# A change to a kernel

A Trainium2 kernel in Tile. Each change is traced through the code before it is run; then its result is given, and at the end why.

## The inputs

From the reference program:

~~~python
kernel_name = 'mk_gps_d4_gnn_r16_6a2144'
~~~

The reference program's inputs, by name, type and shape:

~~~text
x: float32 [3125, 256]
src: int32 [100000]
dst: int32 [100000]
edge_type_7: int32 [100000]
edge_weight: float32 [100000]
edge_weight1: float32 [100000, 1]
L0_gnn_W_src: float32 [256, 256]
L0_gnn_b_src: float32 [256]
L0_gnn_W_dst: float32 [256, 256]
L0_gnn_b_dst: float32 [256]
L0_gnn_attn: float32 [256]
L0_mix_w_qkv: float32 [256, 768]
L0_mix_b_qkv: float32 [768]
L0_mix_kln_g: float32 [32]
L0_mix_kln_b: float32 [32]
L0_mix_vln_g: float32 [32]
L0_mix_vln_b: float32 [32]
L0_mix_w1: float32 [256, 256]
L0_mix_b1: float32 [256]
L0_mix_w2: float32 [256, 256]
L0_mix_b2: float32 [256]
L0_ffn_sW1: float32 [256, 256]
L0_ffn_sb1: float32 [256]
L0_ffn_sW2: float32 [256, 128]
L0_ffn_sb2: float32 [128]
L0_ffn_sW3: float32 [128, 256]
L0_ffn_sb3: float32 [256]
L0_ffn_eW1: float32 [4, 256, 128]
L0_ffn_eb1: float32 [4, 128]
L0_ffn_eW2: float32 [4, 128, 64]
L0_ffn_eb2: float32 [4, 64]
L0_ffn_eW3: float32 [4, 64, 256]
L0_ffn_eb3: float32 [4, 256]
L0_ffn_gW: float32 [256, 4]
L0_ffn_gb: float32 [4]
L1_gnn_weights: float32 [1792, 256]
L1_mix_kln_weight: float32 [8, 1, 32]
L1_mix_kln_bias: float32 [8, 1, 32]
L1_mix_vln_weight: float32 [8, 1, 32]
L1_mix_vln_bias: float32 [8, 1, 32]
L1_ffn_Wr: float32 [256, 8]
L1_ffn_br: float32 [8]
L1_ffn_W1: float32 [8, 256, 512]
L1_ffn_b1: float32 [8, 512]
L1_ffn_W2: float32 [8, 512, 256]
L1_ffn_b2: float32 [8, 256]
L1_ffn_gamma: float32 [256]
L1_ffn_beta: float32 [256]
L2_gnn_W: float32 [256, 256]
L2_gnn_bias: float32 [256]
L2_gnn_gamma: float32 [256]
L2_gnn_beta: float32 [256]
L2_mix_Wqkv: float32 [768, 256]
L2_mix_ln1_g: float32 [256]
L2_mix_ln1_b: float32 [256]
L2_mix_W1: float32 [256, 256]
L2_mix_b1: float32 [256]
L2_mix_W2: float32 [256, 256]
L2_mix_b2: float32 [256]
L2_mix_ln2_g: float32 [256]
L2_mix_ln2_b: float32 [256]
L2_ffn_Wr: float32 [256, 8]
L2_ffn_br: float32 [8]
L2_ffn_ln_g: float32 [8, 256]
L2_ffn_ln_b: float32 [8, 256]
L2_ffn_W1: float32 [8, 256, 1024]
L2_ffn_b1: float32 [8, 1024]
L2_ffn_W2: float32 [8, 1024, 256]
L2_ffn_b2: float32 [8, 256]
L3_gnn_W: float32 [256, 256]
L3_gnn_att_src: float32 [4, 64]
L3_gnn_att_dst: float32 [4, 64]
L3_gnn_We: float32 [1, 256]
L3_gnn_att_edge: float32 [4, 64]
L3_gnn_bias: float32 [256]
L3_gnn_gamma: float32 [256]
L3_gnn_beta: float32 [256]
L3_mix_Wqkv: float32 [256, 768]
L3_mix_Wproj: float32 [256, 256]
L3_mix_bproj: float32 [256]
L3_mix_ln_g: float32 [256]
L3_mix_ln_b: float32 [256]
L3_mix_Wg1: float32 [256, 64]
L3_mix_bg1: float32 [64]
L3_mix_Wg2: float32 [64, 256]
L3_mix_bg2: float32 [256]
L3_ffn_Wr: float32 [256, 8]
L3_ffn_br: float32 [8]
L3_ffn_W1: float32 [8, 256, 256]
L3_ffn_b1: float32 [8, 256]
L3_ffn_g1: float32 [8, 256]
L3_ffn_be1: float32 [8, 256]
L3_ffn_m1: float32 [8, 256]
L3_ffn_v1: float32 [8, 256]
L3_ffn_W2: float32 [8, 256, 256]
L3_ffn_b2: float32 [8, 256]
L3_ffn_g2: float32 [8, 256]
L3_ffn_be2: float32 [8, 256]
L3_ffn_m2: float32 [8, 256]
L3_ffn_v2: float32 [8, 256]
L3_ffn_Wo: float32 [8, 256, 256]
L3_ffn_bo: float32 [8, 256]
~~~

## The kernel

This version passes the check below. Parts that the changes do not touch are left out, as marked.

~~~python
from contextlib import ExitStack
import concourse.bass as bass
import concourse.tile as tile
from concourse import mybir
from concourse._compat import with_exitstack
F32 = mybir.dt.float32
BF16 = mybir.dt.bfloat16
I32 = mybir.dt.int32
AF = mybir.ActivationFunctionType
ALU = mybir.AluOpType
AX = mybir.AxisListType
PSUM = bass.MemoryType.PSUM
DRAM = bass.MemoryType.DRAM
N = 3125
D = 256
E = 100000
BS = 125
NB = N // BS
P = 128
# ... lines 20 to 25 left out
W = NSLOT
# ... lines 27 to 63 left out
def drip(k, ins, amount):
    if k.drip is not None:
        k.drip(ins, amount)
# ... lines 67 to 94 left out
        ps = k.mm.tile([P, 512], F32, name="mm")
# ... lines 96 to 140 left out
            pk = k.agg.tile([P, 4, P], F32, name="agg")
# ... lines 142 to 155 left out
        st = nc.gpsimd.indirect_dma_start(
            out=rec_d, out_offset=bass.IndirectOffsetOnAxis(ap=pos_i[:, c:c + 1], axis=0),
            in_=recs[:, c, :], in_offset=None)
        tc.declare_no_dep(st.ins, group=key, reason="each edge has a place of its own")
# ... lines 160 to 204 left out
    nc.vector.tensor_scalar(s.off, blk, float(D), None, op0=ALU.mult)
# ... lines 206 to 217 left out
def segment_total(k, pool, s, x, H, op, out):
    nc = k.nc
    ident = 0.0 if op == "sum" else -BIG
    o0, o1 = (ALU.mult, ALU.add) if op == "sum" else (ALU.add, ALU.max)
# ... lines 222 to 276 left out
def prepare_edges(k, keep):
# ... lines 278 to 323 left out
    with k.tc.tile_pool(name="lists", bufs=1) as pool:
        for o, rec in ((d, rec_d), (s, rec_s)):
# ... lines 326 to 346 left out
            o.idx = own.tile([P, W], I32, name=o.name + "_idx")
            nc.vector.tensor_copy(o.idx, fc)
            recf = recx.bitcast(F32)
            if o is d:
                for n, i in (("ew", 2), ("ew1", 3)):
# ... lines 352 to 354 left out
            else:
# ... lines 356 to 370 left out
                for n in ("idx", "lo", "off", "w"):
# ... lines 372 to 390 left out
def load_bcast(k, pool, ap, rows, name):
    m = ap.shape[0]
    t = pool.tile([rows, m], F32, name=name)
    k.nc.sync.dma_start(t, bass.AP(tensor=ap.tensor, offset=ap.offset, ap=[[0, rows], [1, m]]))
# ... lines 395 to 403 left out
    st = pool.tile([BS, nb, 6], F32, name="ln_st")
# ... lines 405 to 413 left out
def layer_norm(k, pool, dst, src, nb=NB, eps=1e-5, g=None, b=None):
# ... lines 415 to 419 left out
    if g is not None:
        nc.vector.tensor_tensor(dst, dst, g[:, None, :].to_broadcast([BS, nb, D]), op=ALU.mult)
        nc.vector.tensor_tensor(dst, dst, b[:, None, :].to_broadcast([BS, nb, D]), op=ALU.add)
def transposed(k, dst, src, nb=NB, g=None, b=None):
    nc = k.nc
    for b0 in range(0, nb, 4):
        n = min(4, nb - b0)
        for c in range(2):
# ... lines 428 to 432 left out
            if g is None:
# ... lines 434 to 438 left out
    ps = psum(k)
# ... lines 440 to 444 left out
def mm_n(k, xt, n0, w, extra=()):
    ps = psum(k)
    C, m = w.shape[1], w.shape[2]
    pairs = [(xt[:, c, n0:n0 + BS], w[:, c, :]) for c in range(C)] + list(extra)
    for i, (a, b) in enumerate(pairs):
# ... lines 450 to 456 left out
        return k.nc.scalar.activation(out, ps, AF.Relu, bias=bias)
    return k.nc.vector.tensor_scalar(out, ps, bias, 0.0, op0=ALU.add, op1=ALU.max)
# ... lines 459 to 469 left out
def top2(k, pool, p, R, B, E):
# ... lines 471 to 474 left out
    for i in range(2):
# ... lines 476 to 487 left out
        got.append((o, v))
    return got
def combine(k, pool, got, w1, w2, R, B, E):
    nc = k.nc
    (o1, _), (o2, _) = got
    w = pool.tile([R, B, E], F32, name="gate_w")
    nc.vector.tensor_tensor(w, o1, bc(w1[:, :, None], [R, B, E]), op=ALU.mult)
# ... lines 495 to 508 left out
    ps = psum(k)
# ... lines 510 to 517 left out
def gate_t(k, w, E):
    wt = k.big.tile([E, N], F32, name="gate_t", tag="A")
# ... lines 520 to 537 left out
def gather(k, out, table, idx):
    k.nc.gpsimd.indirect_dma_start(out=out, out_offset=None, in_=table,
                                   in_offset=bass.IndirectOffsetOnAxis(ap=idx, axis=0))
def aggregate(k, gp, s, table, w, acc):
# ... lines 542 to 544 left out
    for g in range(s.ng):
        ps = k.agg.tile([P, 512], F32, name="agg")
        for j in range(GS):
            sl = g * GS + j
            G = gp.tile([P, D], F32, name="rows", bufs=6)
            gather(k, G, table, s.idx[:, sl:sl + 1])
            S = gp.tile([P, BS], F32, name="hot", bufs=4)
            nc.vector.tensor_scalar(S, k.iota[:, :BS], s.lo[:, sl:sl + 1], w[:, sl:sl + 1],
                                    op0=ALU.is_equal, op1=ALU.mult)
            nc.tensor.matmul(ps[:BS, :D], S, G, start=j == 0, stop=j == GS - 1)
# ... lines 555 to 560 left out
def accumulate(k, s, g, acc, ps, before):
    nc = k.nc
    d = acc[:, bass.ds(block_offset(k, nc.vector, s, g, before), D)]
    before.append(nc.vector.tensor_tensor(d, d, ps, op=ALU.add))
def rows_out(k, dram, b, tile_ap):
    k.nc.sync.dma_start(dram[b * BS:(b + 1) * BS, :], tile_ap)
def layer0(k):
    nc, tc, I = k.nc, k.tc, k.ins
    d = k.d
    with tc.tile_pool(name="l0g", bufs=1) as gp:
        a = gp.tile([P, W], F32, name="edge_a")
        xn, xt = k.fresh_norm(gp)
        el_d = k.dpool.tile([N, D], F32, name="el_d")
        er = k.big.tile([BS, NB * D], F32, name="A")
        with tc.tile_pool(name="l0e", bufs=1) as ep:
            wsd = ep.tile([P, 2, 512], F32, name="wsd")
            bsd = ep.tile([1, 512], F32, name="bsd")
            for i, n in enumerate(("src", "dst")):
# ... lines 579 to 583 left out
            for b in range(NB):
# ... lines 585 to 587 left out
                rows_out(k, el_d, b, el)
                nc.vector.tensor_copy(er[:, b * D:(b + 1) * D], ps[:, D:])
            attention0(k, gp, ep, el_d, er, attn, a)
        acc = k.big.tile([BS, NB * D], F32, name="A")
        with tc.tile_pool(name="l0m", bufs=1) as mp:
            aggregate(k, gp, d, el_d, a, acc)
# ... lines 594 to 596 left out
def attention0(k, gp, ep, el_d, er, attn, a):
# ... lines 598 to 601 left out
    for g in range(d.ng):
        r = block_offset(k, nc.tensor, d, g, prods)
        for j in range(GS):
            sl = g * GS + j
            G = gp.tile([P, D], F32, name="rows", bufs=6)
            gather(k, G, el_d, d.idx[:, sl:sl + 1])
            S = gp.tile([P, BS], F32, name="hot", bufs=4)
            nc.vector.tensor_scalar(S, k.iota[:, :BS], d.lo[:, sl:sl + 1], None,
                                    op0=ALU.is_equal)
            pt = k.tp.tile([P, 512], F32, name="tp")
            nc.tensor.transpose(pt[:BS, :P], S, k.ident)
            ST = ep.tile([BS, P], F32, name="hot_t", bufs=2)
            nc.scalar.copy(ST, pt[:BS, :P])
            pe = k.agg.tile([P, 512], F32, name="agg")
            mm = nc.tensor.matmul(pe[:, :D], ST, er[:, bass.ds(r, D)], start=True, stop=True)
            t = ep.tile([P, D], F32, name="msg", bufs=2)
            nc.vector.tensor_tensor(t, pe[:, :D], G, op=ALU.add)
# ... lines 619 to 622 left out
        prods.append(mm)
# ... lines 624 to 642 left out
def kv_blocks(k, mp, pkv, mask, scale):
    out = []
    for m in range(2):
        t = mp.tile([P, P], F32, name=f"bd{m}")
        k.nc.vector.scalar_tensor_tensor(t, pkv[m][:, :P], scale, mask, op0=ALU.mult,
                                         op1=ALU.mult)
        out.append(t)
    return out
def mix0(k, mp, xn, xt):
# ... lines 652 to 655 left out
    for c in range(2):
        rows = wqkv[c * P:(c + 1) * P, :]
        for t, dst in ((0, wq[:, c, :]), (1, wkv[:, c, :D]), (2, wkv[:, c, D:])):
            nc.sync.dma_start(dst.rearrange("p (h d) -> p h d", d=32), head_view(rows, t))
# ... lines 660 to 665 left out
        ps = psum(k)
# ... lines 667 to 670 left out
    for i, n in enumerate(("kln_g", "vln_g", "kln_b", "vln_b")):
# ... lines 672 to 680 left out
    for b0 in range(0, NB, 2):
        n = min(2, NB - b0)
        G = n * 16
# ... lines 684 to 690 left out
        center_heads(k, mp, v, m[:, :G], G)
        r = mp.tile([BS, 32], F32, name="kv_r", bufs=2)
        var_heads(k, mp, v, r[:, :G], G)
        nc.vector.tensor_scalar(r[:, :G], r[:, :G], 1.0 / 32, 1e-5, op0=ALU.mult, op1=ALU.add)
        nc.scalar.activation(r[:, :G], r[:, :G], AF.Sqrt)
        nc.vector.reciprocal(r[:, :G], r[:, :G])
        nc.vector.tensor_tensor(v, v, bc(r[:, :G, None], [BS, G, 32]), op=ALU.mult)
# ... lines 698 to 706 left out
    for n0, nn in NT:
# ... lines 708 to 710 left out
        for m in range(2):
            drip(k, nc.scalar.activation(q[:, m, :nn], mm_t(k, wq, m * P, P, xt, n0, nn),
                                         AF.Identity, bias=bq[:, m:m + 1]), 2.0)
        for m in range(2):
            ps = psum(k)
            nc.tensor.matmul(ps[:, :nn], bd[m], q[:, m, :nn], start=True, stop=True)
            drip(k, nc.vector.tensor_tensor(ret[:, m, :nn], ps[:, :nn], xt[:, m, n0:n0 + nn],
                                            op=ALU.add), 1.0)
        for f in range(2):
            drip(k, nc.scalar.activation(h[:, f, :nn], mm_t(k, w1, f * P, P, ret, 0, nn), AF.Gelu,
                                         bias=b1[:, f:f + 1]), 2.0)
        for j in range(nn // BS):
            b = n0 // BS + j
            ps = mm_n(k, h, j * BS, w2, [bias_row(k, b2)])
            drip(k, add_to_x(k, mp, b, ps, None if xn is None else xn[:, b, :]), 2.0)
def add_to_x(k, mp, b, ps, other):
    nc = k.nc
    r = nc.vector.tensor_tensor(k.x[:, b, :], k.x[:, b, :], ps, op=ALU.add)
    if other is not None:
        nc.vector.tensor_tensor(k.x[:, b, :], k.x[:, b, :], other, op=ALU.add)
    return r
def center_heads(k, mp, v, m, G):
# ... lines 733 to 735 left out
    nc.vector.tensor_tensor(v, v, bc(m[:, :, None], [BS, G, 32]), op=ALU.subtract)
def var_heads(k, mp, v, r, G):
    sq = mp.tile([BS, 32, 32], F32, name="kv_sq", bufs=2)
    k.nc.scalar.activation(sq[:, :G, :], v, AF.Square)
    k.nc.vector.tensor_reduce(r, sq[:, :G, :], AX.X, ALU.add)
def ffn0(k):
    nc, tc, I = k.nc, k.tc, k.ins
    E = 4
    with tc.tile_pool(name="f0", bufs=1) as fp:
# ... lines 745 to 769 left out
        for n0, nn in NT:
            h1 = fp.tile([P, 2, 500], F32, name="h1", bufs=2)
            h2 = fp.tile([P, 1, 500], F32, name="h2", bufs=2)
            for f in range(2):
                drip(k, relu(k, h1[:, f, :nn], mm_t(k, sw1, f * P, P, xt, n0, nn),
                             sb1[:, f:f + 1]), 2.0)
            drip(k, relu(k, h2[:, 0, :nn], mm_t(k, sw2, 0, P, h1, 0, nn), sb2[:, 0:1]), 2.0)
            g2 = fp.tile([64, E, 500], F32, name="g2", bufs=2)
            for e in range(E):
                g1 = fp.tile([P, 1, 500], F32, name="g1", bufs=2)
                drip(k, relu(k, g1[:, 0, :nn], mm_t(k, ew1[e], 0, P, xt, n0, nn),
                             eb1[:, e:e + 1]), 2.0)
                drip(k, relu(k, g2[:, e, :nn], mm_t(k, ew2[e], 0, 64, g1, 0, nn),
                             eb2[:, e:e + 1]), 1.0)
            for j in range(nn // BS):
                b = n0 // BS + j
# ... lines 786 to 798 stand in the diff
    T = 7
    with tc.tile_pool(name="l1g", bufs=1) as gp:
        for n in ("idx", "lo", "off", "w"):
            setattr(s, n, fetch(k, gp, s, n))
# ... lines 803 to 820 left out
        acc = k.big.tile([BS, NB * D], F32, name="A")
# ... lines 822 to 826 left out
def mix1(k, mp, xn, xt):
# ... lines 828 to 832 left out
    for b0 in range(0, NB, 2):
        n = min(2, NB - b0)
        G = n * 8
# ... lines 836 to 839 left out
        nc.vector.tensor_reduce(m[:, :G], xv, AX.X, ALU.add)
        nc.vector.tensor_scalar(m[:, :G], m[:, :G], 1.0 / 32, None, op0=ALU.mult)
        nc.vector.tensor_tensor(v, xv, bc(m[:, :G, None], [BS, G, 32]), op=ALU.subtract)
        r = mp.tile([BS, 32], F32, name="kv_r", bufs=2)
        var_heads(k, mp, v, r[:, :G], G)
        nc.vector.tensor_scalar(r[:, :G], r[:, :G], 1.0 / 31, None, op0=ALU.mult)
        nc.scalar.activation(r[:, :G], r[:, :G], AF.Sqrt)
        nc.vector.tensor_scalar(r[:, :G], r[:, :G], 1e-5, None, op0=ALU.add)
        nc.vector.reciprocal(r[:, :G], r[:, :G])
        nc.vector.tensor_tensor(v, v, bc(r[:, :G, None], [BS, G, 32]), op=ALU.mult)
        kv = mp.tile([BS, 2, 2, D], F32, name="kv", bufs=2)
        for i, t in enumerate("kv"):
# ... lines 852 to 863 left out
        ps = psum(k)
# ... lines 865 to 868 left out
def ffn1(k):
    nc, tc, I = k.nc, k.tc, k.ins
    E, F, FT = 8, 512, 4
    cap = -(-N * 5 // (4 * E))
    with tc.tile_pool(name="f1", bufs=1) as fp:
# ... lines 874 to 881 left out
        ps = psum(k)
# ... lines 883 to 901 left out
        for i in range(2):
# ... lines 903 to 906 left out
            rows = fp.tile([P, 1 + 2 + FT], F32, name="rowsf")
            nc.vector.tensor_copy(rows[:, 0:1], ex)
            for c in range(2 + FT):
                size, off = (D, c) if c < 2 else (F, c - 2)
                nc.vector.tensor_scalar(rows[:, 1 + c:2 + c], ex, float(size), float(off * P),
                                        op0=ALU.mult, op1=ALU.add)
                nc.vector.tensor_tensor(rows[:, 1 + c:2 + c], rows[:, 1 + c:2 + c], k.part,
                                        op=ALU.add)
            ri = fp.tile([P, 1 + 2 + FT], I32, name=f"rowsi{i}")
            nc.vector.tensor_copy(ri, rows)
            a = fp.tile([P, 2, F], F32, name=f"w1_{i}")
            for c in range(2):
                gather(k, a[:, c, :], w1r, ri[:, 1 + c:2 + c])
            b = fp.tile([P, FT, D], F32, name=f"w2_{i}")
            b1t = fp.tile([P, FT], F32, name=f"b1_{i}")
            for c in range(FT):
                gather(k, b[:, c, :], w2r, ri[:, 3 + c:4 + c])
                gather(k, b1t[:, c:c + 1], b1r, ri[:, 3 + c:4 + c])
            b2t = fp.tile([P, D], F32, name="b2t")
            gather(k, b2t, I["L1_ffn_b2"], ri[:, 0:1])
# ... lines 927 to 931 left out
            w1.append(a)
            w2.append(b)
            b1.append(b1t)
# ... lines 935 to 951 left out
def layer2(k):
    nc, tc, I = k.nc, k.tc, k.ins
    d = k.d
    with tc.tile_pool(name="l2g", bufs=1) as gp:
# ... lines 956 to 961 left out
        with tc.tile_pool(name="l2e", bufs=1) as ep:
            ew = fetch(k, ep, d, "ew")
            to_col(k, ewc, ew)
            tot = ep.tile([P, 1, W], F32, name="edge_t")
            segment_total(k, ep, d, ew[:, None, :], 1, "sum", tot)
            deg_d = k.dpool.tile([P * W, 1], F32, name="deg_d")
            nc.sync.dma_start(deg_d.rearrange("(p f) o -> p (f o)", p=P), tot[:, 0, :])
            for b in range(NB):
                gather(k, deg[:, b:b + 1], deg_d, d.selfpos[:, b:b + 1])
# ... lines 971 to 978 left out
        h_d = k.dpool.tile([N, D], F32, name="h_d")
        for b in range(NB):
            ps = mm_n(k, xt, b * BS, w)
            h = gp.tile([BS, D], F32, name="hrow", bufs=3)
            nc.scalar.activation(h, ps, AF.Copy, scale=dinv[:, b:b + 1])
            rows_out(k, h_d, b, h)
        acc = k.big.tile([BS, NB * D], F32, name="A")
        with tc.tile_pool(name="l2m", bufs=1) as mp:
            aggregate(k, gp, d, h_d, ewc, acc)
            mix2(k, mp, xn, xt)
        av = acc.rearrange("p (b d) -> p b d", d=D)
        for b in range(NB):
            nc.vector.scalar_tensor_tensor(av[:, b, :], av[:, b, :], dinv[:, b:b + 1],
                                           xn[:, b, :], op0=ALU.mult, op1=ALU.add)
        nc.vector.tensor_tensor(av, av, bc(bias[:, None, :], [BS, NB, D]), op=ALU.add)
        layer_norm(k, gp, av, av, NB, 1e-5, gam, bet)
        nc.vector.tensor_tensor(k.x, k.x, av, op=ALU.add)
# ... lines 996 to 1000 left out
    nc.vector.tensor_scalar(t, ps, 0.0, None, op0=ALU.min)
    nc.scalar.activation(t, t, AF.Exp)
    nc.vector.scalar_tensor_tensor(out, ps, 0.0, t, op0=ALU.max, op1=ALU.add)
def mix2(k, mp, xn, xt):
# ... lines 1005 to 1008 left out
    for dst, ap in ((wqkv, I["L2_mix_Wqkv"]), (w1, I["L2_mix_W1"]), (w2, I["L2_mix_W2"])):
        for o0 in range(0, ap.shape[0], D):
            raw = mp.tile([P, 2, D], F32, name="raw")
            nc.sync.dma_start(raw, ap[o0:o0 + D, :].rearrange("(a p) c -> p a c", p=P))
            for c in range(2):
# ... lines 1014 to 1017 left out
                evac(k, dst[:, c, o0:o0 + D], pt[:, :D])
# ... lines 1019 to 1025 left out
        ps = mm_n(k, xt, b * BS, wqkv[:, :, D:])
# ... lines 1027 to 1035 left out
    for m in range(2):
# ... lines 1037 to 1040 left out
        bd.append(t)
    for n0, nn in NT:
# ... lines 1043 to 1072 left out
        xb = k.x[:, b0:b0 + nb, :]
        nc.vector.tensor_tensor(xb, xb, x1[:, :nb, :], op=ALU.add)
# ... lines 1075 to 1128 left out
def ffn2(k):
# ... lines 1130 to 1140 left out
    with tc.tile_pool(name="f2", bufs=1) as fp:
# ... lines 1142 to 1189 left out
        with tc.tile_pool(name="f2w", bufs=2) as wp:
            before = []
            for g in range(NG2):
# ... lines 1193 to 1199 left out
                before.append(nc.sync.dma_start(w2, w2r[:, bass.ds(r, 2), :, :]))
# ... lines 1201 to 1224 left out
        with tc.tile_pool(name="f2y", bufs=6) as yp:
            for b in range(NB):
                for a, v in enumerate((v1, v2)):
                    yr = yp.tile([BS, D], F32, name="yr")
                    gather(k, yr, ys_d, pos[:, a * NB + b:a * NB + b + 1])
                    nc.vector.scalar_tensor_tensor(k.x[:, b, :], yr, v[:, b:b + 1], k.x[:, b, :],
                                                   op0=ALU.mult, op1=ALU.add)
def layer3(k):
# ... lines 1233 to 1235 left out
    with tc.tile_pool(name="l3g", bufs=1) as gp:
# ... lines 1237 to 1242 left out
        xp_d = k.dpool.tile([N, D], F32, name="xp_d")
        with tc.tile_pool(name="l3e", bufs=1) as ep:
            attention3(k, gp, ep, w, xt, xp_d, al)
        acc = k.big.tile([BS, NB * D], F32, name="A")
        with tc.tile_pool(name="l3m", bufs=1) as mp:
            nc.vector.memset(acc, 0.0)
            adds = []
            for g in range(d.ng):
                ps = k.agg.tile([P, 512], F32, name="agg")
                for j in range(GS):
                    sl = g * GS + j
                    G = gp.tile([P, D], F32, name="rows", bufs=6)
                    gather(k, G, xp_d, d.idx[:, sl:sl + 1])
                    S = gp.tile([P, BS], F32, name="hot", bufs=4)
# ... lines 1257 to 1265 left out
        av = acc.rearrange("p (b d) -> p b d", d=D)
        nc.vector.tensor_tensor(av, av, bc(bias[:, None, :], [BS, NB, D]), op=ALU.add)
        layer_norm(k, gp, av, av, NB, 1e-5, gam, bet)
        nc.vector.tensor_tensor(av, av, xn, op=ALU.add)
        nc.vector.scalar_tensor_tensor(k.x, av, 0.0, k.x, op0=ALU.max, op1=ALU.add)
    ffn3(k)
def attention3(k, gp, ep, w, xt, xp_d, al):
# ... lines 1273 to 1275 left out
    rows = {n: load_bcast(k, ep, I["L3_gnn_" + n].rearrange("a b -> (a b)"), P, n)
# ... lines 1277 to 1290 left out
        ps = mm_n(k, xt, b * BS, w)
# ... lines 1292 to 1299 left out
        st = nc.gpsimd.indirect_dma_start(
            out=ad_d, out_offset=bass.IndirectOffsetOnAxis(ap=d.selfpos[:, b:b + 1], axis=0),
            in_=a_d[:, b, :], in_offset=None)
        tc.declare_no_dep(st.ins, group="scatter_a", reason="each node has a place of its own")
# ... lines 1304 to 1319 left out
    for sl in range(d.ng * GS):
        gather(k, col[:, sl, :], as_d, d.idx[:, sl:sl + 1])
    L = k.big.tile([P, H, W], F32, name="A")
# ... lines 1323 to 1344 left out
def mix3(k, mp, xn, xt):
# ... lines 1346 to 1359 left out
    for i, (n0, nn) in enumerate(NT):
# ... lines 1361 to 1384 left out
    for m in range(2):
# ... lines 1386 to 1389 left out
        bd.append(t)
    for n0, nn in NT:
# ... lines 1392 to 1409 left out
        for j in range(nb):
            ps = mm_n(k, gt, j * BS, wp, [bias_row(k, bp)])
            xb = k.x[:, b0 + j, :]
            nc.vector.tensor_tensor(xb, xb, ps, op=ALU.add)
def ffn3(k):
    nc, tc, I = k.nc, k.tc, k.ins
    E = 8
    with tc.tile_pool(name="f3", bufs=1) as fp:
# ... lines 1418 to 1421 left out
        st = []
        for i in "12":
# ... lines 1424 to 1436 left out
            st.append((c["g"], c["b"]))
# ... lines 1438 to 1441 left out
        for e in range(E):
            ws = []
            for n in ("W1", "W2", "Wo"):
                t = fp.tile([P, 2, D], F32, name="w_" + n, bufs=2)
                nc.sync.dma_start(t, I["L3_ffn_" + n][e].rearrange("(c p) m -> p c m", p=P))
                ws.append(t)
            for n0, nn in NT:
                a, a0 = xt, n0
                for i in range(2):
                    h = fp.tile([P, 2, 500], F32, name=f"h{i}", bufs=2)
                    for f in range(2):
                        nc.scalar.activation(h[:, f, :nn], mm_t(k, ws[i], f * P, P, a, a0, nn),
                                             AF.Relu, scale=st[i][0][:, e, f:f + 1],
                                             bias=st[i][1][:, e, f:f + 1])
                    a, a0 = h, 0
                for j in range(nn // BS):
                    b = n0 // BS + j
                    xb = k.x[:, b, :]
                    if e == 0:
                        pb = psum(k)[:BS, :D]
                        nc.tensor.matmul(pb, wt[:, b * BS:(b + 1) * BS], bo, start=True, stop=True)
                        nc.vector.tensor_tensor(xb, xb, pb, op=ALU.add)
                    ps = mm_n(k, a, j * BS, ws[2])
                    nc.vector.scalar_tensor_tensor(xb, ps, w[:, b, e:e + 1], xb, op0=ALU.mult,
                                                   op1=ALU.add)
                    if e == E - 1:
                        nc.sync.dma_start(k.out[b * BS:(b + 1) * BS, :], xb)
NS = NB
OV = 12
SL = NS + OV
# ... lines 1472 to 1476 left out
GQ = 4
# ... lines 1478 to 1506 left out
def fixed_places(k, pool):
# ... lines 1508 to 1575 left out
    ov = t_("ov")
    nc.vector.tensor_scalar(ov, rank, 32.5, None, op0=ALU.is_gt)
    To = t_("To", 1)
    nc.vector.scalar_tensor_tensor(junk, ov, 1.0, last, op0=ALU.mult, op1=ALU.mult, accum_out=To)
    caro = carries(k, pool, To, whole, 1)
    orank = t_("orank")
    nc.vector.tensor_tensor_scan(orank, m, ov, caro, op0=ALU.mult, op1=ALU.add)
    nc.vector.tensor_tensor(orank, orank, rank, op=ALU.subtract)
    nc.vector.tensor_tensor(orank, orank, ov, op=ALU.mult)
# ... lines 1585 to 1597 left out
    nc.vector.tensor_scalar(slot, shi, -1.0, float(NS), op0=ALU.mult, op1=ALU.add)
    nc.vector.tensor_tensor(slot, slot, ov, op=ALU.mult)
# ... lines 1600 to 1605 left out
    nc.vector.scalar_tensor_tensor(code, shi, float(P), slo, op0=ALU.mult, op1=ALU.add)
# ... lines 1607 to 1609 left out
    nc.vector.scalar_tensor_tensor(code, code, float(P), lo, op0=ALU.mult, op1=ALU.add)
# ... lines 1611 to 1614 left out
    for j in range(NB):
        nc.vector.scalar_tensor_tensor(junk, shi, float(j), ov, op0=ALU.is_equal, op1=ALU.mult,
                                       accum_out=V[:, 28 + j:29 + j])
    ps = psum(k)
# ... lines 1619 to 1635 left out
def place(k, keep):
    nc, tc = k.nc, k.tc
    e = k.e = Ctx()
    e.ew = keep.tile([P, NB, SL], F32, name="e_ew")
# ... lines 1640 to 1646 left out
    with tc.tile_pool(name="place", bufs=1) as pool:
# ... lines 1648 to 1651 left out
        for i in range(NB):
# ... lines 1653 to 1657 left out
            loads.append(nc.sync.dma_start(
# ... lines 1659 to 1673 left out
            for w, t in enumerate((code, e.ew, e.ew1)):
                nc.scalar.copy(t[:, i, :], ps[:, w * SL:(w + 1) * SL])
    with tc.tile_pool(name="decode", bufs=1) as pool:
# ... lines 1677 to 1691 left out
        e.idx = keep.tile([P, NB, SL], I32, name="e_idx")
        nc.vector.scalar_tensor_tensor(y, sh, float(BS), sl, op0=ALU.mult, op1=ALU.add)
        nc.vector.tensor_copy(e.idx, y)
# ... lines 1695 to 1717 left out
def hot_rows(k, pool, dram, i, s0, n, dt, name, bufs):
    raw = pool.tile([P, GQ * P], BF16, name=name + "_r", bufs=bufs)
    bcast_rows(k, raw[:, :n * P], dram, i, s0, n)
    t = pool.tile([P, GQ * P], dt, name=name, bufs=bufs)
# ... lines 1722 to 1734 left out
    return t
def quarter_reduce(k, pool, x, H, op, out):
    nc = k.nc
    t = pool.tile([P, H, 32], F32, name="qr_t", bufs=2)
# ... lines 1739 to 1744 stand in the diff
    nc.scalar.copy(parts[0], t)
    r = pool.tile(list(t.shape), F32, name="sr_r", bufs=3)
    nc.vector.tensor_tensor(r, t, parts[0], op=ALU.subtract)
    nc.scalar.copy(parts[1], r)
    nc.vector.tensor_tensor(parts[2], r, parts[1], op=ALU.subtract)
def tables0(k, xt, el3):
    nc, I = k.nc, k.ins
    el_d = k.dpool.tile([N, ZW], F32, name="el_d")
    er3_d = k.dpool.tile([N, 3 * ZW], BF16, name="er3_d")
    er_d = k.dpool.tile([N, D], F32, name="er_d")
    with k.tc.tile_pool(name="l0t", bufs=1) as ep:
# ... lines 1756 to 1766 left out
        for b in range(NB):
# ... lines 1768 to 1770 left out
            rows_out(k, el_d, b, t)
# ... lines 1772 to 1782 left out
    return el_d, er3_d, er_d
def fast_layer0(k):
# ... lines 1785 to 1788 left out
    elab = k.big.tile([BS, NB, 2, ZW], BF16, name="A")
    raw = k.big.tile([P, NB * D], F32, name="xn")
    elc = raw.bitcast(BF16)[:BS, :NB * ZW].rearrange("p (b z) -> p b z", z=ZW)
    zo_a = raw[:, NB * ZW // 2:NB * ZW // 2 + OV * ZW].rearrange("p (o z) -> p o z", z=ZW)
    el3 = (elab[:, :, 0, :], elab[:, :, 1, :], elc)
    el_d, er3_d, er_d = tables0(k, xt, el3)
    with tc.tile_pool(name="l0s", bufs=1) as sp:
        k.drip = scatter_overflow(k, sp)
# ... lines 1797 to 1803 stand in the diff
        k.drip = None
def sum_edges0(k, xt, el3, el_d, er3_d, er_d, zo_a):
    nc, tc, I, e = k.nc, k.tc, k.ins, k.e
    with tc.tile_pool(name="l0e", bufs=1) as ep:
# ... lines 1808 to 1813 left out
        zo_b = ep.tile([P, OV, ZW], F32, name="zo_b")
        e.dlb = ep.tile([P, NB, SL], BF16, name="dlb")
        nc.vector.tensor_copy(e.dlb, e.dl)
        st = {}
        def begin(i):
            b = st[i] = Ctx()
            b.er3 = ep.tile([BS, 3, ZW], BF16, name="er3", bufs=2)
            nc.sync.dma_start(b.er3.rearrange("p t z -> p (t z)"), er3_d[i * BS:(i + 1) * BS, :])
            b.er = ep.tile([BS, D], F32, name="er", bufs=2)
# ... lines 1823 to 1833 stand in the diff
            nc.vector.tensor_scalar(t[:, :n * P], t[:, :n * P], k.part, None, op0=ALU.is_equal)
            return t
        def score(b, s, z):
            jk = ep.tile([P, ZW], BF16, name="jk")
            nc.vector.scalar_tensor_tensor(jk, z, 0.0, at, op0=ALU.max, op1=ALU.mult,
                                           accum_out=b.score[:, s:s + 1])
        def overflow(i):
            b = st[i]
            for o0 in range(0, OV, LQ):
                n = min(LQ, OV - o0)
                DT = hot(e.dlT_d, i, NS + o0, n, "hotd")
                for u in range(n):
# ... lines 1846 to 1849 left out
                    zo = b.zo[:, o0 + u, :]
                    nc.vector.tensor_tensor(zo, z, zo, op=ALU.add)
                    score(b, NS + o0 + u, zo)
            nc.vector.memset(b.zo[:, :, D:D + 1], 1.0)
        def scores(i, g):
            b, s0 = st[i], g * LQ
            DT = hot(e.dlT_d, i, s0, LQ, "hotd")
            ST = hot(e.slT_d, i, s0, LQ, "hots")
            zt = b.z[g] = ep.tile([P, LQ, ZW], F32, name="z", bufs=8)
            nc.vector.memset(zt[:, :, D:D + 1], 1.0)
            for u in range(LQ):
# ... lines 1861 to 1868 left out
                drip(k, nc.scalar.copy(zt[:, u, :D], z[:, :D]), 1.0)
                score(b, s, z)
        def soft(i):
# ... lines 1872 to 1892 left out
            b.agg = k.agg.tile([P, 512], F32, name="agg")[:BS, :D + 1]
        def sums(i, s0, n, rows):
            b = st[i]
            hd = dst_hot(k, ep, i, s0, n)
            for u in range(n):
                s = s0 + u
                pd = ep.tile([P, P], F32, name="whot", bufs=5)
# ... lines 1900 to 1905 stand in the diff
            nc.vector.tensor_scalar(rec[:, 0:1], b.agg[:, D:], -1.0, None, op0=ALU.mult)
            nc.vector.tensor_scalar(rec[:, 1:2], b.agg[:, D:], 1e-30, None, op0=ALU.max)
            nc.vector.reciprocal(rec[:, 1:2], rec[:, 1:2])
            nc.vector.scalar_tensor_tensor(b.er, b.er, rec[:, 0:1], b.agg[:, :D], op0=ALU.mult,
                                           op1=ALU.add)
            nc.vector.scalar_tensor_tensor(k.x[:, i, :], b.er, rec[:, 1:2], k.x[:, i, :],
# ... lines 1912 to 1917 stand in the diff
                if g == 0:
                    begin(i)
                if g == NG - 1:
                    overflow(i)
# ... lines 1922 to 1940 stand in the diff
                              bc(k.iotab[:, None, :], [P, n, P]), op=ALU.is_equal)
    return t
def node_sums(k, pool, i):
    nc, e = k.nc, k.e
    c = Ctx()
    def begin():
        c.ab = pool.tile([P, SL, 7], BF16, name="ns_ab", bufs=2)
        split3(k, pool, e.ew[:, i, :], c.ab[:, :, 0:3], [P, SL], "ns_a")
        split3(k, pool, e.ew1[:, i, :], c.ab[:, :, 3:6], [P, SL], "ns_b")
        nc.vector.memset(c.ab[:, :, 6:7], 1.0)
        c.ps = psum(k)
    def add(s0):
        n = min(LQ, SL - s0)
        hd = dst_hot(k, pool, i, s0, n)
        for u in range(n):
            nc.tensor.matmul(c.ps[:7, :BS], c.ab[:, s0 + u, :], hd[:, u, :BS], start=s0 + u == 0,
# ... lines 1957 to 1965 left out
    return [begin] + [lambda s0=s0: add(s0) for s0 in range(0, SL, LQ)] + [end]
def hot_src(k, pool, e, i, s0, n):
    nc = k.nc
    S = pool.tile([P, GQ, P], F32, name="hotsrc", bufs=2)
    nc.vector.tensor_tensor(S[:, :n, :], bc(e.sl[:, i, s0:s0 + n, None], [P, n, P]),
                            bc(k.iota[:, None, :], [P, n, P]), op=ALU.is_equal)
    return S
def weighted_hot(k, pool, e, i, s, w):
    t = pool.tile([P, P], F32, name="whot", bufs=5)
    if w is None:
# ... lines 1976 to 1979 left out
def overflow_places(k, keep):
    nc, e = k.nc, k.e
    C = NB * OV
# ... lines 1983 to 1986 left out
    with k.tc.tile_pool(name="l1o", bufs=1) as op:
# ... lines 1988 to 1994 left out
        rec = lrec.rearrange("p (i o) w -> p i o w", o=OV)
# ... lines 1996 to 2000 left out
        nc.vector.tensor_copy(shf.rearrange("p (i o) -> p i o", o=OV), e.sh[:, :, NB:])
# ... lines 2002 to 2007 left out
        ps = psum(k)
# ... lines 2009 to 2030 left out
def scatter_overflow(k, pool):
    nc, tc, e = k.nc, k.tc, k.e
    C = NB * OV
    d = Ctx()
    d.c, d.sum, d.every = 0, 0.0, 1.0
    def step(ins):
        c = d.c
        i, o = divmod(c, OV)
        d.c += 1
        if o == 0:
            d.lpos = pool.tile([P, OV], I32, name="lpos", bufs=2)
            nc.sync.dma_start(d.lpos, e.lpos_d[:, c:c + OV])
            d.lrec = pool.tile([P, OV, 4], F32, name="lrec", bufs=2)
            nc.sync.dma_start(d.lrec, e.lrec_d[:, c:c + OV, :])
        st = nc.gpsimd.indirect_dma_start(
            out=e.lov_d, out_offset=bass.IndirectOffsetOnAxis(ap=d.lpos[:, o:o + 1], axis=0),
            in_=d.lrec[:, o, :], in_offset=None)
        tc.declare_no_dep(st.ins, group="scatter_l", reason="each edge has a place of its own")
        tc.add_to_no_dep_group("scatter_l", st.ins)
        if ins is not None:
            tc.add_manual_dep(st.ins, ins.ins.name, mybir.DependencyInfo(
                mybir.DependencyClass.Sync, mybir.DependencyReason.DATA), reason="spread")
    def more(ins, amount):
        d.sum += amount
        while d.sum >= d.every and d.c < C:
            d.sum -= d.every
# ... lines 2057 to 2060 left out
    more.state, more.rest = d, rest
# ... lines 2062 to 2087 left out
LG = 5
def weights1(k, pool, o, j, w):
    nc = k.nc
    c = Ctx()
    def count(s0):
        n = min(LG, L1S - s0)
        if s0 == 0:
# ... lines 2095 to 2097 left out
            c.cnt = k.agg.tile([P, 512], F32, name="agg")[:7, :BS]
        S = pool.tile([P, LG, P], BF16, name="l_hot", bufs=3)
        nc.vector.tensor_tensor(S[:, :n, :], bc(o.slb[:, j, s0:s0 + n, None], [P, n, P]),
                                bc(k.iotab[:, None, :], [P, n, P]), op=ALU.is_equal)
        for u in range(n):
            nc.tensor.matmul(c.cnt, c.oh[:, s0 + u, :], S[:, u, :BS], start=s0 + u == 0,
# ... lines 2104 to 2137 left out
def fast_layer1(k):
    nc, tc, I = k.nc, k.tc, k.ins
    T = 7
    with tc.tile_pool(name="l1g", bufs=1) as gp:
# ... lines 2142 to 2160 left out
        with tc.tile_pool(name="l1m", bufs=1) as mp:
            k.e.dlb = gp.tile([P, NB, SL], BF16, name="dlb")
            nc.vector.tensor_copy(k.e.dlb, k.e.dl)
# ... lines 2164 to 2171 left out
            for j in range(NB):
                steps = side(j + 1)
                agg = k.agg.tile([P, 512], F32, name="agg")[:BS, :D]
                for s in range(L1S):
                    G = gp.tile([P, D], F32, name="rows", bufs=16)
                    gather(k, G, y_d, o.yidx[:, j, s:s + 1])
                    S = gp.tile([P, P], F32, name="hot", bufs=10)
                    nc.vector.tensor_scalar(S, k.iota, o.sl[:, j, s:s + 1], ws[j][:, s:s + 1],
                                            op0=ALU.is_equal, op1=ALU.mult)
                    nc.tensor.matmul(agg, S[:, :BS], G, start=s == 0, stop=s == L1S - 1)
                    n = len(steps) * (s + 1) // L1S - len(steps) * s // L1S
                    for f in steps[len(steps) * s // L1S:len(steps) * s // L1S + n]:
                        f()
# ... lines 2185 to 2224 stand in the diff
        w = load_w(k, gp, I["L2_gnn_W"], "w")
        deg = gp.tile([BS, NB], F32, name="deg")
        nc.vector.tensor_scalar(deg, e.nd[:BS, :, 0], 1.0, None, op0=ALU.add)
        dinv = gp.tile([BS, NB], F32, name="dinv")
# ... lines 2229 to 2235 left out
        h_d = k.dpool.tile([N, D], F32, name="h_d")
        av = k.big.tile([BS, NB, D], F32, name="A")
        for b in range(NB):
            ps = mm_n(k, xt, b * BS, w)
            nc.scalar.activation(av[:, b, :], ps, AF.Copy, scale=dinv[:, b:b + 1])
            rows_out(k, h_d, b, av[:, b, :])
        res_d = k.dpool.tile([N, D], F32, name="res2_d")
        with tc.tile_pool(name="l2m", bufs=1) as mp:
# ... lines 2244 to 2251 stand in the diff
        bias = load_bcast(k, gp, I["L2_gnn_bias"], BS, "bias")
        gam = load_bcast(k, gp, I["L2_gnn_gamma"], BS, "gam")
        bet = load_bcast(k, gp, I["L2_gnn_beta"], BS, "bet")
        for b in range(NB):
            nc.vector.scalar_tensor_tensor(av[:, b, :], av[:, b, :], dinv[:, b:b + 1],
                                           xn[:, b, :], op0=ALU.mult, op1=ALU.add)
        nc.vector.tensor_tensor(av, av, bc(bias[:, None, :], [BS, NB, D]), op=ALU.add)
        layer_norm(k, gp, av, av, NB, 1e-5, gam, bet)
        nc.vector.tensor_tensor(k.x, k.x, av, op=ALU.add)
# ... lines 2261 to 2268 left out
XW = D + 4
def tables3(k, gp, xt, xp3, a_s, a_d, kh):
    nc, I = k.nc, k.ins
    H, C = 4, 64
    xp_d = k.dpool.tile([N, XW], F32, name="xp_d")
    with k.tc.tile_pool(name="l3t", bufs=1) as pp:
        w = load_w(k, pp, I["L3_gnn_W"], "w")
        rows = {n: load_bcast(k, pp, I["L3_gnn_" + n].rearrange("a b -> (a b)"), P, n)
                for n in ("att_src", "att_dst", "We", "att_edge")}
        nc.vector.tensor_tensor(rows["We"], rows["We"], rows["att_edge"], op=ALU.mult)
        nc.vector.tensor_reduce(kh, rows["We"].rearrange("p (h c) -> p h c", c=C), AX.X, ALU.add)
        for b in range(NB):
            xp = pp.tile([BS, XW], F32, name="xp", bufs=3)
            nc.scalar.copy(xp[:, :D], mm_n(k, xt, b * BS, w))
            for n, a in (("att_src", a_s), ("att_dst", a_d)):
                t = pp.tile([BS, D], F32, name="att", bufs=2)
                nc.vector.tensor_tensor(t, xp[:, :D], rows[n][:BS], op=ALU.mult)
# ... lines 2286 to 2288 left out
            rows_out(k, xp_d, b, xp)
            split_rows(k, pp, xp, [t[:, b, :] for t in xp3])
    return xp_d
def fast_layer3(k):
# ... lines 2293 to 2295 left out
    res_d = k.dpool.tile([N, D], F32, name="res_d")
    with tc.tile_pool(name="l3g", bufs=1) as gp:
# ... lines 2298 to 2300 left out
        xpab = k.big.tile([BS, NB, 2, XW], BF16, name="A")
# ... lines 2302 to 2309 left out
        xp_d = tables3(k, gp, xt, xp3, a_s, a_d, kh)
        with tc.tile_pool(name="l3e", bufs=1) as ep:
# ... lines 2312 to 2323 left out
            ndl = e.ew
            nc.vector.tensor_scalar(ndl, e.dl, -1.0, None, op0=ALU.mult)
            dt_b = ep.tile([P, SL * P], BF16, name="dt_b")
            ovr = k.big.tile([P, 2, OV, XW], F32, name="xt")
            st = {}
# ... lines 2329 to 2343 stand in the diff
                bcast_rows(k, ST, e.slT_d, i, s0, LQ)
                nc.vector.tensor_scalar(ST, ST, k.part, None, op0=ALU.is_equal)
                zt = b.z[g] = ep.tile([P, LQ, XW], F32, name="z", bufs=8)
                for u in range(LQ):
# ... lines 2348 to 2358 left out
            def logits(i):
# ... lines 2360 to 2363 left out
                for g in range(NS // LQ):
                    o = L[:, g * LQ:(g + 1) * LQ, :]
                    nc.vector.tensor_tensor(o, o, b.z[g][:, :, D:], op=ALU.add)
                nc.vector.tensor_tensor(L[:, NS:, :], L[:, NS:, :], b.ov[:, :, D:], op=ALU.add)
# ... lines 2368 to 2383 left out
            def weights(i):
# ... lines 2385 to 2396 left out
                b.agg = k.agg.tile([P, 512], F32, name="agg")[:BS, :XW]
            def sums(i, s0, n, rows):
                b = st[i]
                near = ep.tile([P, LQ, P], BF16, name="near", bufs=2)
                for u in range(n):
                    nc.scalar.activation(near[:, u, :], k.iota, AF.Abs,
                                         bias=ndl[:, i, s0 + u:s0 + u + 1])
                hd = ep.tile([P, LQ, P], F32, name="whot", bufs=3)
                nc.scalar.activation(hd[:, :n, :], near[:, :n, :], AF.Relu, bias=k.ones[:, 0:1],
                                     scale=-1.0)
                rv = rows[:, :, :D].rearrange("p u (h c) -> p u h c", c=C)
                nc.vector.tensor_tensor(rv, rv, bc(b.L[:, s0:s0 + n, :, None], [P, n, H, C]),
                                        op=ALU.mult)
                nc.vector.tensor_copy(rows[:, :, D:], b.L[:, s0:s0 + n, :])
                for u in range(n):
# ... lines 2412 to 2417 stand in the diff
                r = ep.tile([BS, D], F32, name="res", bufs=2)
                rv = r.rearrange("p (h c) -> p h c", c=C)
                nc.vector.tensor_tensor(rv, b.xp.rearrange("p (h c) -> p h c", c=C),
                                        bc(sp[:, :, None], [BS, H, C]), op=ALU.mult)
                nc.vector.tensor_tensor(r, r, b.agg[:, :D], op=ALU.add)
                nc.vector.scalar_tensor_tensor(sp, b.agg[:, D:], 1e-16, sp, op0=ALU.add,
                                               op1=ALU.add)
                nc.vector.reciprocal(sp, sp)
                nc.vector.tensor_tensor(rv, rv, bc(sp[:, :, None], [BS, H, C]), op=ALU.mult)
# ... lines 2427 to 2432 stand in the diff
                    if g == 0:
                        begin(i)
# ... lines 2435 to 2441 stand in the diff
                if t >= 0:
# ... lines 2443 to 2455 stand in the diff
        xn = k.big.tile([BS, NB, D], F32, name="xn")
        nc.sync.dma_start(xn, xn_d.rearrange("(b p) d -> p b d", p=BS))
        av = k.big.tile([BS, NB, D], F32, name="A")
        nc.sync.dma_start(av, res_d.rearrange("(b p) d -> p b d", p=BS))
# ... lines 2460 to 2463 left out
        nc.vector.tensor_tensor(av, av, bc(bias[:, None, :], [BS, NB, D]), op=ALU.add)
        layer_norm(k, gp, av, av, NB, 1e-5, gam, bet)
        nc.vector.tensor_tensor(av, av, xn, op=ALU.add)
        nc.vector.scalar_tensor_tensor(k.x, av, 0.0, k.x, op0=ALU.max, op1=ALU.add)
    ffn3(k)
@with_exitstack
def gnn_stack(ctx: ExitStack, tc: tile.TileContext, ins, out, layers=4):
    k = Ctx()
    k.tc, k.nc, k.ins, k.out, k.turn, k.drip = tc, tc.nc, ins, out, False, None
# ... lines 2473 to 2487 left out
        fixed_places(k, st.enter_context(tc.tile_pool(name="fixed", bufs=1)))
# ... lines 2489 to 2500 left out
def pools(k, st, tag):
    def pool(name, **kw):
        return st.enter_context(k.tc.tile_pool(name=name + tag, **kw))
# ... lines 2504 to 2506 left out
    k.agg = pool("agg", bufs=2, space=PSUM)
    k.keep = pool("keep", bufs=1)
def start_x(k, st):
    nc = k.nc
    k.big = st.enter_context(k.tc.tile_pool(name="big", bufs=1))
# ... lines 2512 to 2543 left out
~~~

## The check

Each version is built for the chip and then run in the instruction-level simulator with its race detector on. The run must end, and the outputs must be finite and agree with the reference within bounds. A version can fail by a data race, a semaphore race, a deadlock, NaN or inf, wrong values, a read of memory that it has not written, or a refusal by the build. The simulator fills memory that was never written with NaN and refuses most reads of bytes that still belong to an earlier tile. Tile gives a tile its slot at its first write; tiles of one tag take their slots in the order in which the code first writes them, while other ready work may be reordered; a deadlock over slots is found when the kernel is built.

## Change 1, to the kernel above

~~~diff
--- before.py
+++ after.py
@@ -786,13 +786,15 @@
                 ps = mm_n(k, h2, j * BS, sw3, [bias_row(k, sb3),
                                                (wt[:, n0 + j * BS:n0 + (j + 1) * BS], eb3)])
                 xb = k.x[:, b, :]
-                drip(k, nc.vector.tensor_tensor(xb, xb, ps, op=ALU.add), 4.0)
+                drip(k, nc.vector.tensor_tensor(xb, xb, ps, op=ALU.add), 2.0)
                 for e in range(E):
                     pe = psum(k)[:BS, :D]
                     nc.tensor.matmul(pe, g2[:, e, j * BS:(j + 1) * BS], ew3[:, e, :], start=True,
                                      stop=True)
-                    nc.vector.scalar_tensor_tensor(xb, pe, w[:, b, e:e + 1], xb, op0=ALU.mult,
-                                                   op1=ALU.add)
+                    r = nc.vector.scalar_tensor_tensor(xb, pe, w[:, b, e:e + 1], xb, op0=ALU.mult,
+                                                       op1=ALU.add)
+                    if e == 1:
+                        drip(k, r, 2.0)
 def layer1(k):
     nc, tc, I = k.nc, k.tc, k.ins
     s = k.s
@@ -1739,6 +1741,7 @@
     nc.vector.transpose(t.rearrange("p h d -> p (h d)"), x.rearrange("p h d -> p (h d)"))
     nc.vector.tensor_reduce(out, t, AX.X, op)
 LQ = 5
+OG = [(g * OV // 5, (g + 1) * OV // 5) for g in range(5)]
 ZW = D + 2
 def split_rows(k, pool, t, parts):
     nc = k.nc
@@ -1797,7 +1800,7 @@
         k.drip.state.every = NS / 6
         sum_edges0(k, xt, el3, el_d, er3_d, er_d, zo_a)
         with tc.tile_pool(name="l0m", bufs=1) as mp:
-            k.drip.state.every = 1.7
+            k.drip.state.every = 2.2
             mix0(k, mp, None, xt)
         ffn0(k)
         k.drip.rest()
@@ -1823,11 +1826,11 @@
             nc.sync.dma_start(b.er, er_d[i * BS:(i + 1) * BS, :])
             b.score = ep.tile([P, SL], F32, name="score", bufs=2)
             b.z = {}
-        def gathers(i):
-            b = st[i]
             b.zo = zo_b if i % 2 else zo_a
-            for o in range(OV):
-                gather(k, b.zo[:, o, :], el_d, e.idx[:, i, NS + o:NS + o + 1])
+        def gathers(i, o0, o1):
+            for o in range(o0, o1):
+                gather(k, (zo_b if i % 2 else zo_a)[:, o, :], el_d,
+                       e.idx[:, i, NS + o:NS + o + 1])
         def hot(dram, i, s0, n, name):
             t = ep.tile([P, LQ * P], BF16, name=name, bufs=2)
             bcast_rows(k, t[:, :n * P], dram, i, s0, n)
@@ -1900,6 +1903,11 @@
                 nc.scalar.activation(pd, hd[:, u, :], AF.Copy, scale=b.p[:, s:s + 1])
                 nc.tensor.matmul(b.agg, pd[:, :BS], rows[:, u, :D + 1], start=s == 0,
                                  stop=s == SL - 1)
+        def overflow_sums(i, g):
+            o0, o1 = OG[g]
+            sums(i, NS + o0, o1 - o0, st[i].zo[:, o0:o1, :])
+            if i + 2 < NB:
+                gathers(i + 2, o0, o1)
         def finish(i):
             b = st[i]
             rec = ep.tile([BS, 2], F32, name="rec", bufs=2)
@@ -1912,6 +1920,8 @@
                                            op0=ALU.mult, op1=ALU.add)
         NG = NS // LQ
         LAG = 3
+        for i in range(2):
+            gathers(i, 0, OV)
         for t in range(NB * NG + NG + LAG):
             i, g = divmod(t, NG)
             if i < NB:
@@ -1922,19 +1932,14 @@
                 scores(i, g)
                 if g == NG - 1:
                     soft(i)
-            start = i if g == LAG - 2 and i < NB else None
             t -= NG + LAG - 1
             if t >= 0:
                 i, g = divmod(t, NG)
                 if i < NB:
                     sums(i, g * LQ, LQ, st[i].z[g])
+                    overflow_sums(i, g)
                     if g == NG - 1:
-                        for o0 in range(0, OV, LQ):
-                            n = min(LQ, OV - o0)
-                            sums(i, NS + o0, n, st[i].zo[:, o0:o0 + n, :])
                         finish(i)
-            if start is not None:
-                gathers(start)
 def dst_hot(k, pool, i, s0, n):
     t = pool.tile([P, LQ, P], BF16, name="dsthot", bufs=3)
     k.nc.vector.tensor_tensor(t[:, :n, :], bc(k.e.dlb[:, i, s0:s0 + n, None], [P, n, P]),
@@ -2185,40 +2190,46 @@
                 nc.vector.tensor_tensor(k.x[:, j, :], k.x[:, j, :], agg, op=ALU.add)
             mix1(k, mp, xn, xt)
     ffn1(k)
-def dense_sums(k, ep, i, h_d, hv, res_d, dlb):
+def dense_sums(k, ep, i, h_d, hv, res_d, dlb, rows):
     nc, e = k.nc, k.e
     def hots(s0, n):
         hd = ep.tile([P, GQ, P], BF16, name="dsthot", bufs=2)
         nc.vector.tensor_tensor(hd[:, :n, :], bc(dlb[:, i, s0:s0 + n, None], [P, n, P]),
                                 bc(k.iotab[:, None, :], [P, n, P]), op=ALU.is_equal)
-        out = []
+        pd = ep.tile([P, GQ, P], F32, name="whot", bufs=2)
         for u in range(n):
-            pd = ep.tile([P, P], F32, name="whot", bufs=4)
-            nc.scalar.activation(pd, hd[:, u, :], AF.Copy, scale=e.ew[:, i, s0 + u:s0 + u + 1])
-            out.append(pd)
-        return out
+            nc.scalar.activation(pd[:, u, :], hd[:, u, :], AF.Copy,
+                                 scale=e.ew[:, i, s0 + u:s0 + u + 1])
+        return pd
     agg = k.agg.tile([P, 512], F32, name="agg")[:BS, :D]
-    rows = []
-    for o in range(OV):
-        G = ep.tile([P, D], F32, name="rows", bufs=OV)
-        gather(k, G, h_d, e.idx[:, i, NS + o:NS + o + 1])
-        rows.append(G)
-    for s0 in range(0, NS, GQ):
+    for g, s0 in enumerate(range(0, NS, GQ)):
         n = min(GQ, NS - s0)
         S = hot_src(k, ep, e, i, s0, n)
         pa = psum(k)
-        for u, pd in enumerate(hots(s0, n)):
-            nc.tensor.matmul(pa[:, u * P:(u + 1) * P], S[:, u, :], pd, start=True, stop=True)
+        pd = hots(s0, n)
+        for u in range(n):
+            nc.tensor.matmul(pa[:, u * P:(u + 1) * P], S[:, u, :], pd[:, u, :], start=True,
+                             stop=True)
         A = ep.tile([P, GQ, P], F32, name="dense", bufs=2)
         evac(k, A[:, :n, :], pa[:, :n * P].rearrange("p (u d) -> p u d", d=P))
+        if g:
+            o0 = 2 * (g - 1)
+            pd = hots(NS + o0, 2)
+            for o in range(o0, o0 + 2):
+                nc.tensor.matmul(agg, pd[:, o - o0, :BS], rows[i * OV + o], start=o == 0, stop=False)
+                overflow_row(k, ep, rows, h_d, i * OV + o + OR)
         for u in range(n):
-            nc.tensor.matmul(agg, A[:BS, u, :BS], hv[:, s0 + u, :], start=s0 + u == 0, stop=False)
-    for o0 in range(0, OV, GQ):
-        for u, pd in enumerate(hots(NS + o0, GQ)):
-            nc.tensor.matmul(agg, pd[:, :BS], rows[o0 + u], start=False, stop=o0 + u == OV - 1)
+            nc.tensor.matmul(agg, A[:BS, u, :BS], hv[:, s0 + u, :], start=False,
+                             stop=s0 + u == NS - 1)
     r = ep.tile([BS, D], F32, name="res")
     nc.vector.tensor_tensor(r, hv[:, i, :], agg, op=ALU.add)
     rows_out(k, res_d, i, r)
+OR = 10
+def overflow_row(k, ep, rows, h_d, n):
+    i, o = divmod(n, OV)
+    if i < NB:
+        G = rows[n] = ep.tile([P, D], F32, name="rows", bufs=OR)
+        gather(k, G, h_d, k.e.idx[:, i, NS + o:NS + o + 1])
 def fast_layer2(k):
     nc, tc, I, e = k.nc, k.tc, k.ins, k.e
     with tc.tile_pool(name="l2g", bufs=1) as gp:
@@ -2244,8 +2255,11 @@
             with tc.tile_pool(name="l2e", bufs=1) as ep:
                 dlb = ep.tile([P, NB, SL], BF16, name="dlb")
                 nc.vector.tensor_copy(dlb, e.dl)
+                rows = {}
+                for n in range(OR):
+                    overflow_row(k, ep, rows, h_d, n)
                 for i in range(NB):
-                    dense_sums(k, ep, i, h_d, av, res_d, dlb)
+                    dense_sums(k, ep, i, h_d, av, res_d, dlb, rows)
                 mix2(k, mp, xn, xt)
         av = k.big.tile([BS, NB, D], F32, name="A")
         nc.sync.dma_start(av, res_d.rearrange("(b p) d -> p b d", p=BS))
@@ -2329,15 +2343,15 @@
             def begin(i):
                 b = st[i] = Ctx()
                 b.z = {}
+                b.ov = ovr[:, i % 2]
                 b.DT = dt_b if i % 2 else dt_a
                 bcast_rows(k, b.DT, e.dlT_d, i, 0, SL)
                 nc.vector.tensor_scalar(b.DT, b.DT, k.part, None, op0=ALU.is_equal)
                 b.xp = ep.tile([BS, D], F32, name="xprow", bufs=2)
                 nc.sync.dma_start(b.xp, xp_d[i * BS:(i + 1) * BS, :D])
-            def gathers(i):
-                st[i].ov = ovr[:, i % 2]
-                for o in range(OV):
-                    gather(k, st[i].ov[:, o, :], xp_d, e.idx[:, i, NS + o:NS + o + 1])
+            def gathers(i, o0, o1):
+                for o in range(o0, o1):
+                    gather(k, ovr[:, i % 2, o, :], xp_d, e.idx[:, i, NS + o:NS + o + 1])
             def select(i, g):
                 b, s0 = st[i], g * LQ
                 ST = ep.tile([P, LQ * P], BF16, name="hots", bufs=2)
@@ -2412,6 +2426,11 @@
                     s = s0 + u
                     nc.tensor.matmul(b.agg, hd[:, u, :BS], rows[:, u, :], start=s == 0,
                                      stop=s == SL - 1)
+            def overflow_sums(i, g):
+                o0, o1 = OG[g]
+                sums(i, NS + o0, o1 - o0, st[i].ov[:, o0:o1, :])
+                if i + 2 < NB:
+                    gathers(i + 2, o0, o1)
             def finish(i):
                 b = st[i]
                 sp = b.sp
@@ -2427,6 +2446,8 @@
                 rows_out(k, res_d, i, r)
             NG = NS // LQ
             LAG = 3
+            for i in range(2):
+                gathers(i, 0, OV)
             for t in range(NB * NG + NG + LAG):
                 i, g = divmod(t, NG)
                 if i < NB:
@@ -2435,7 +2456,6 @@
                     select(i, g)
                     if g == NG - 1:
                         logits(i)
-                start = i if g == LAG - 2 and i < NB else None
                 if g == LAG - 2 and 0 < i <= NB:
                     weights(i - 1)
                 t -= NG + LAG - 1
@@ -2443,13 +2463,9 @@
                     i, g = divmod(t, NG)
                     if i < NB:
                         sums(i, g * LQ, LQ, st[i].z[g])
+                        overflow_sums(i, g)
                         if g == NG - 1:
-                            for o0 in range(0, OV, LQ):
-                                n = min(LQ, OV - o0)
-                                sums(i, NS + o0, n, st[i].ov[:, o0:o0 + n, :])
                             finish(i)
-                if start is not None:
-                    gathers(start)
         bias = load_bcast(k, gp, I["L3_gnn_bias"], BS, "bias")
         gam = load_bcast(k, gp, I["L3_gnn_gamma"], BS, "gam")
         bet = load_bcast(k, gp, I["L3_gnn_beta"], BS, "bet")
~~~

### Trace

1. Hunks, in order.
 - ffn0: one drip of 4.0 becomes 2.0, and a drip of 2.0 is added on the `e == 1` result `r`.
 - `OG`: five index pairs over OV.
 - fast_layer0: `every` goes from 1.7 to 2.2.
 - sum_edges0: `b.zo` is set in `begin`. `gathers(i, o0, o1)` writes slices of `zo_a`/`zo_b`. `overflow_sums` is new, two blocks are gathered before the loop, and the tail sums and `start` are removed.
 - dense_sums: `whot` becomes [P, GQ, P] with 2 buffers. The `rows` tiles become a running ring of OR = 10. Overflow matmuls move between the dense ones, and the start and stop flags on the `agg` bank change.
 - fast_layer2: a `rows` dict and ten gathers before the loop.
 - fast_layer3: the sum_edges0 changes again, on `ovr`.

2. ffn0. `drip` calls `k.drip(ins, amount)` or nothing, and a step takes `ins.ins.name`. Is `r` an object of that kind? It is what a vector builder returned, as was the `tensor_tensor` result dripped before. E = 4, so e == 1 occurs once per j. The total stays 4.0 per block. With 2.2 fewer scatters occur in mix0, and `while ... d.c < C` bounds them. `k.drip.rest()` after ffn0 is there for the remainder; its body is left out. Nothing else in ffn0's code alters.

3. OG with OV = 12: g=0 (0,2), g=1 (2,4), g=2 (4,7), g=3 (7,9), g=4 (9,12). These are contiguous and cover 12. NG = 25 // 5 = 5, so g never leaves the list. Widths are 2, 2, 3, 2, 3, all at most LQ = 5, so `dst_hot` and `near` tiles are wide enough.

4. sum_edges0, timing. `begin(i)` runs at t = 5i, `overflow(i)` at 5i+4, `soft(i)` at 5i+4, and `sums(i, g)` at 5i+7+g. `overflow_sums(i, g)` comes right after and then gathers block i+2 into the same places.
 - First trips: `gathers(0)` and `gathers(1)` are traced before the loop, after `tables0` wrote `el_d`. `overflow(0)` at t=4 reads `zo_a`, already gathered.
 - Middle, i = 10: places 0 and 1 are read at t=57, then gathered for block 12. Places 9 to 11 are read and refilled at t=61. `overflow(12)` is at t=64, after all of them.
 - Last: i = 23 and 24 give i+2 = 25 and 26, stopped by `if i + 2 < NB`.
 Could a gather land before the matmul that reads the old row? The gather writes `(zo_b if i % 2 else zo_a)[:, o, :]`, the very bytes in `rows[:, u, :D + 1]`, traced later on the same tile; Tile records that write-after-read and makes the semaphore.

5. The accumulation in the same function. Order for block i: s = 0–4, 25–26, 5–9, 27–28, 10–14, 29–31, 15–19, 32–33, 20–24, 34–36. `start=s == 0` is the first and `stop=s == SL - 1` (36) the last. `finish(i)` follows in trip 5i+11. Two `agg` slots: block i+2 takes its tile at 5i+14. The flags agree with the new order. The ones column is refreshed by `memset(b.zo[:, :, D:D + 1], 1.0)` in `overflow`, after the gather.

6. fast_layer3. `logits(i)` at 5i+4 reads `b.ov`, `weights(i)` comes at 5i+6, and sums at 5i+7+g. Gathers for i+2 end at 5i+11, and `logits(i+2)` is at 5i+14. `b.ov` is set in `begin`, before the first reader. `sums` scales rows in place before its matmuls; the refill comes after both. Flags are again s = 0 first and s = 36 last. `weights` has its `agg` tile at 5i+6, and the second successor takes one at 5i+16, after `finish` at 5i+11. This function holds together.

7. dense_sums, ring. `overflow_row` for n = 0–9 runs before the loop. Row i*12+o is read by its matmul, and only then does n+10 take a tile. Row 10's first write needs the slot of row 0, whose only reader is the matmul traced just before; no cycle. Row 11 of block 0 is made after o = 1 is used, well before its own use. The last, n = 300 and up, gives i = 25 and is skipped. Space: `rows` falls by 2 × 1024 B, while `whot` rises from 4 × 512 to 2 × 2048 B, also 2048; the sum is level.

8. dense_sums, accumulation by hand. `range(0, NS, GQ)` gives s0 = 0, 4, ..., 24, so g = 0..6.
 - g = 0: `if g:` is false. The loop then issues four matmuls into `agg` with `start=False`, for s = 0, 1, 2, 3. These are now the first writes to this tile.
 - g = 1: o0 = 0, and the first overflow matmul has `start=o == 0`, which is True. Then o = 1 with False, then dense s = 4–7 with False.
 - g = 6: o0 = 10, with o = 10 and 11; then s = 24 with `stop=s0 + u == NS - 1` True.
 The start flag therefore falls on the fifth matmul of the group. Is the partial sum of s = 0–3 kept? The Trainium skill's PSUM page says a `first_mm` matmul clears the written bits of the whole bank in the quadrants it writes and overwrites the elements it writes. Its output is `agg`, [:BS, :D], the same 125 × 256 region as the earlier four. Their sum is replaced.

9. Could the order save it? All are TensorE matmuls on one tile with overlapping output, and matmuls start and complete in program order by the skill's TensorE page. `overflow_row` only adds gathers. Nothing moves o = 0 ahead of s = 0.

10. What the four early matmuls do. The bank was used by an earlier `agg` tile, whose matmuls set bits on its columns; without a start they add to old data there. That junk does not survive, since the o = 0 matmul overwrites the full region, so no old value or NaN reaches `r` by this path. Whether the simulator counts that accumulation as a forbidden read of an earlier tile's bytes is not settled by the printed lines.

11. Size of the loss. Each dense slot s multiplies `hv[:, s0 + u, :]`, source block s. For all 25 destination blocks, the dense-slot messages from source blocks 0–3, 4 of the 25 dense slots, vanish from `agg`. `r = hv + agg` goes to `res_d`, then layer norm, `k.x`, and layer 3. Part of the neighbour sum is missing, finite and far past rounding.

12. Weighing. The early gathers into `zo` and `ovr` are ordered by the tile dependencies, and their accumulation flags agree. The misplaced start in dense_sums is certain on every schedule: it discards the dense products of four source blocks per destination and raises no error on the chip. A refusal of the accumulation onto an earlier tile's bytes would come sooner but is only possible. The forecast is finite wrong values.

Verdict before the run: it gives wrong values (chance of passing: 3 in 100).

### Result

The version read memory that it had not written, or went out of bounds.

~~~text
RuntimeError: Attempt to read data for psum tensor agg_34406 (id: 1917) accessed memory that's potentially conflicting with
  - agg_31882 (line 2179, id: 1722)
~~~

## Trying a fix

Step 8 found this fault. Step 10's open question is answered: `agg_34406` is likely `dense_sums`' tile, read by its unstarted s = 0 matmul, and `agg_31882`, line 2179, is the `agg` tile of `fast_layer1`. The start flag must move to that first dense matmul.

~~~diff
--- before.py
+++ after.py
@@ -2217,8 +2217,8 @@
             pd = hots(NS + o0, 2)
             for o in range(o0, o0 + 2):
-                nc.tensor.matmul(agg, pd[:, o - o0, :BS], rows[i * OV + o], start=o == 0, stop=False)
+                nc.tensor.matmul(agg, pd[:, o - o0, :BS], rows[i * OV + o], start=False, stop=False)
                 overflow_row(k, ep, rows, h_d, i * OV + o + OR)
         for u in range(n):
-            nc.tensor.matmul(agg, A[:BS, u, :BS], hv[:, s0 + u, :], start=False,
+            nc.tensor.matmul(agg, A[:BS, u, :BS], hv[:, s0 + u, :], start=s0 + u == 0,
                              stop=s0 + u == NS - 1)
     r = ep.tile([BS, D], F32, name="res")
~~~

Each `agg` group now starts once, at s = 0, adds 24 more dense and 12 overflow products, and stops at s = 24. The whole [:BS, :D] region is overwritten before anything accumulates. No tile, buffer count or dependency is added. The remaining risk is a fault in the reordered layer 3, which the first error may have hidden; its gathers and flags agree on the printed lines, so passing is likely. Chance of passing: 91 in 100.

The patched version passed the check.

The passing run confirms that one start on the first dense matmul is enough, and shows no second fault in layer 3; the patched version was not run on a chip. The patch cures the fault: it changes two flags, adds no order and gives up nothing of the change. The rotating overflow rows and the spread gathers stay. No other printed place needs the same mending, though no run tested the other hunks alone.

## Why change 1 failed

The PSUM page's accumulate rule decides the case: a matmul without start adds where the written bit is set, so it needs the bytes already there. Those belonged to an earlier tile on the same slot, whose group had set the bits, and the check refuses such a read. Before the change, the dense matmuls came first in the group and carried `start=s0 + u == 0`, so no old byte was needed.

A chip would be harmed too. By the PSUM page, the start at o = 0 clears the bits of the bank in the written quadrants and overwrites `agg`, so the products of s = 0 to 3 are lost without an error (not run).

The trace in hindsight. Steps 8 and 9 found the misplaced start. Step 10 went wrong: it saw that the four early matmuls "add to old data there", then left the refusal as "not settled by the printed lines", and step 12 called it "only possible". It was all but settled. The check states that most reads of bytes that still belong to an earlier tile are refused, and an accumulating matmul reads its destination wherever the bit is set. The printed `pools` gives `k.agg` two buffers, and the group in `fast_layer1` starts with `start=s == 0`, so bits were set before layer 2.

Step 10's claim that old data cannot reach `r` is true but decides nothing here, because the read is refused before `r` is formed. The verdict, wrong values, therefore named the wrong failure, though it rightly expected the version to fail.

Step 12's view that the early gathers and their flags in layers 0 and 3 hold together agrees with the pass of the patched version, which keeps them.

To carry over. When matmuls of one PSUM group are reordered, check that the start flag sits on the first one issued; a matmul without start ahead of it adds, wherever the written bit is set, to whatever an earlier tile on that slot left, which this checker refuses before values are compared. A start issued later in the group discards the partial sum in the elements that it writes.
